# A change to a kernel

A Trainium2 kernel in raw Bass. Each change is traced through the code before it is run; then its result is given, and at the end why.

## The inputs

From the reference program:

~~~python
kernel_name = 'mk_seq_postln_d2_jaxref_r8_6aff57'
~~~

The reference program's inputs, by name, type and shape:

~~~text
L0_attn_x: float32 [2, 512, 512]
L0_attn_codes_attn: int32 [4, 512, 512]
L0_attn_scales_attn: float32 [4, 512, 8]
L0_attn_codes_gu: int32 [2, 1792, 512]
L0_attn_scales_gu: float32 [2, 1792, 8]
L0_attn_codes_down: int32 [512, 1792]
L0_attn_scales_down: float32 [512, 28]
L0_attn_lora_A_h: float32 [6, 16, 512]
L0_attn_lora_A_down: float32 [16, 1792]
L0_attn_lora_B_attn: float32 [4, 512, 16]
L0_attn_lora_B_gu: float32 [2, 1792, 16]
L0_attn_lora_B_down: float32 [512, 16]
L0_ffn_codes: int32 [512, 512]
L0_ffn_absmax: float32 [512, 8]
L0_ffn_lora_A: float32 [64, 512]
L0_ffn_lora_B: float32 [512, 64]
L1_attn_Wqkv: float32 [512, 384]
L1_attn_bqkv: float32 [384]
L1_attn_Wo: float32 [128, 512]
L1_attn_bo: float32 [512]
L1_ffn_A: float32 [64, 16, 512]
L1_ffn_B: float32 [64, 512, 16]
L1_ffn_Wr: float32 [64, 512]
~~~

## The kernel

This version passes the check below. Parts that the changes do not touch are left out, as marked.

~~~python
from contextlib import ExitStack
import concourse.bass as bass
from concourse import mybir
P = 128
H = 512
KT = H // P
TOK = 1024
TT = TOK // P
SEQ = 512
NB = TOK // SEQ
TPB = SEQ // P
FF = 1792
NF = FF // P
QB = 64
RANK = 16
FFN_RANK = 64
HD = 128
EXPERTS, TOPK, ERANK = 64, 16, 16
ER = EXPERTS * ERANK
# ... lines 20 to 34 left out
       0.7229568362236023, 1.0]
def line(sign, a, b):
    slope = sign * (NF4[b] - NF4[a]) / (b - a)
# ... lines 38 to 44 stand in the diff
    chunks += [("g", 0), ("u", 0), ("g", 1), ("u", 1), ("d", 0)]
# ... lines 46 to 52 stand in the diff
SPLIT = [c for c in CHUNKS if c[0] not in "qk"]
SCALED = [c for c in CHUNKS if c[0] not in "qkv"]
RING_CODES = 3
RING_W = 3
RING_PLANE = 3
RING_H = 5
RING_GU = 2
RING_LN = 4
def vector_order():
    order = []
    def lut(c):
        j = CHUNKS.index(c)
        order.append(("lut", c))
        if j and CHUNKS[j - 1] in SPLIT:
# ... lines 67 to 112 stand in the diff
    gi = len(GROUPS) - 1
    for r in range(TT + 6):
        if r < TT:
            order += [("down", gi, t) for t in range(2 * r, min(2 * r + 2, TT))]
            order.append(("stat", 0, r))
# ... lines 118 to 124 left out
        if 0 <= r - 4 < TT:
            order.append(("norm", 1, r - 4))
        if 0 <= r - 5 < TT:
            order.append(("turn", 1, r - 5))
    for b in range(NB):
        order += [("qkv", b), ("vturn", b)]
# ... lines 131 to 147 stand in the diff
    with ExitStack() as ctx:
        bn6 = ctx.enter_context(nc.sbuf_tensor("bn6", [P, RING_LN, 6], F32))
        mv = ctx.enter_context(nc.sbuf_tensor("mv", [P, RING_LN, 2], F32))
# ... lines 151 to 156 stand in the diff
        def sem(name):
            return ctx.enter_context(nc.semaphore(name))
        code = at("code", 0, [P, RING_CODES, 512], I32)
        scale = at("scale", 6, [P, RING_CODES, 512])
# ... lines 161 to 163 left out
        act_f = at("act_f", 30, [P, 2, 512])
        xs = at("xs", 34, [P, KT, TOK])
        x_hi = at("x_hi", 50, [P, KT, TOK], F32R)
        x_lo = at("x_lo", 66, [P, KT, TOK], F32R)
        m1_hi = at("m1_hi", 82, [P, KT, H], F32R)
        m1_lo = at("m1_lo", 90, [P, KT, H], F32R)
        h_hi = at("h_hi", 50, [P, RING_H, TOK], F32R)
        h_lo = at("h_lo", 70, [P, RING_H, TOK], F32R)
# ... lines 172 to 181 stand in the diff
        p4 = at("p4", 141, [P, TOK], F32R)
        a4_hi = at("a4_hi", 205, [P, KT, P], F32R)
        x1_hi = at("x1_hi", 146, [P, KT, TOK], F32R)
        x1_lo = at("x1_lo", 162, [P, KT, TOK], F32R)
        gu_hi = at("gu_hi", 178, [P, RING_GU, 2, KT, P], F32R)
        gu_lo = at("gu_lo", 186, [P, RING_GU, 2, KT, P], F32R)
# ... lines 188 to 190 left out
        lb_qkv = at("lb_qkv", 192, [3 * RANK, 512])
        bu4 = at("bu4", 194, [P, FF], F32R)
        la_d = at("la_d", 201, [P, 512])
# ... lines 194 to 209 stand in the diff
        eb_lo = at("eb_lo", 130, [P, ER // P, H], F32R)
        wqkv_raw = at("wqkv_raw", 194, [P, KT, 3 * HD])
        wout_raw = at("wout_raw", 200, [P, H])
        br_qkv = at("br_qkv", 202, [P, 3])
        wqkv_hi = at("wqkv_hi", 82, [P, KT, 3 * HD], F32R)
        wqkv_lo = at("wqkv_lo", 88, [P, KT, 3 * HD], F32R)
        wout_hi = at("wout_hi", 94, [P, H], F32R)
        wout_lo = at("wout_lo", 96, [P, H], F32R)
# ... lines 218 to 221 left out
        k_hi = at("k_hi", 4, [P, SEQ], F32R)
        k_lo = at("k_lo", 6, [P, SEQ], F32R)
        vT = at("vT", 8, [P, SEQ])
        v_hi = at("v_hi", 10, [P, TPB, HD], F32R)
        v_lo = at("v_lo", 12, [P, TPB, HD], F32R)
# ... lines 227 to 234 stand in the diff
        left1 = at("left1", 24, [P, 2, EXPERTS])
        left2 = at("left2", 24.5, [P, 2, EXPERTS])
        gexp = at("gexp", 25, [P, 2, EXPERTS])
        gate = at("gate", 25.5, [P, 2, EXPERTS])
        sc_qkv = at("sc_qkv", 205, [P, 12, H // QB])
# ... lines 240 to 246 left out
        ginv = at("ginv", 26.75, [P, 2])
        bank = [ctx.enter_context(nc.psum_tensor(f"bank{i}", [P, 512], F32)) for i in range(8)]
# ... lines 249 to 254 stand in the diff
        s_ps = bank[6:8]
        oT_ps = bank[3]
        score_ps = bank[2:4]
        hid_ps = bank[6:8]
# ... lines 259 to 261 left out
        x_in = sem("x_in")
        eye_in = sem("eye_in")
        lora_in = sem("lora_in")
        lorad_in = sem("lorad_in")
        loraf_in = sem("loraf_in")
        bgu_in = sem("bgu_in")
        a4_in = sem("a4_in")
# ... lines 269 to 272 left out
        weight_ready = sem("weight_ready")
        lora_ready = sem("lora_ready")
        lora_added = sem("lora_added")
        eye_mid = sem("eye_mid")
        hi_done = sem("hi_done")
        lo_done = sem("lo_done")
        xhi_done = sem("xhi_done")
        xlo_done = sem("xlo_done")
        m1_ready = sem("m1_ready")
        m1_third = sem("m1_third")
        m1_f = sem("m1_f")
        m1hi_done = sem("m1hi_done")
        m1lo_done = sem("m1lo_done")
        x1_ready = sem("x1_ready")
# ... lines 287 to 290 left out
        bprep_done = sem("bprep_done")
# ... lines 292 to 294 left out
        gate_ready = sem("gate_ready")
        unit_ready = sem("unit_ready")
        silu_done = sem("silu_done")
        h_done = sem("h_done")
        hhi_done = sem("hhi_done")
        hlo_done = sem("hlo_done")
# ... lines 301 to 306 stand in the diff
        norm_done = sem("norm_done")
        turn_ready = sem("turn_ready")
# ... lines 309 to 311 left out
        attn_in = sem("attn_in")
        bo_in = sem("bo_in")
        ea_in = sem("ea_in")
        eb_in = sem("eb_in")
        whi_done = sem("whi_done")
        wlo_done = sem("wlo_done")
# ... lines 318 to 341 left out
        V, T = vector_order(), tensor_order()
        TAIL = tail_order()
        def split_no(c):
            return SPLIT.index(c) + 1
# ... lines 346 to 352 stand in the diff
        n = 0
        for x in TAIL:
            if x[0] in ("turn", "vturn", "pturn", "hturn"):
                turn_no[x] = n
                n += 2 if x[0] == "hturn" else 1
# ... lines 358 to 367 left out
        def dest(c):
# ... lines 369 to 376 left out
            if kind == "d":
                return wd_hi[:, k % RING_H, :], wd_lo[:, k % RING_H, :]
            return wff_hi[:, k, :], wff_lo[:, k, :]
        def shaped(c, w):
            return w.rearrange("p (k o) -> p k o", k=KT) if c[0] in "gu" else w
# ... lines 382 to 404 stand in the diff
                if c in SCALED:
                    i = SCALED.index(c)
                    if i >= RING_CODES:
                        before = CHUNKS.index(SCALED[i - RING_CODES])
                        sp.wait_ge(weight_ready, before + 1)
                    src = scales[i].unsqueeze(1).to_broadcast([2, QB, 512])
                    for g in range(2):
# ... lines 412 to 431 stand in the diff
                sp.dma_start(out[t * P:(t + 1) * P, :], rows[:, t, :]).then_inc(out_done, 16)
            sp.wait_ge(out_done, 16 * TT)
# ... lines 434 to 439 stand in the diff
                if kind == "lut":
                    c = item[1]
                    j = CHUNKS.index(c)
                    w = wf[:, j % RING_W, :]
                    pool.wait_ge(lut_step, 6 * (j + 1))
                    if j >= RING_W:
                        before = [x for x in CHUNKS[:j - RING_W + 1] if x in SPLIT]
                        if before:
                            pool.wait_ge(lo_done, split_no(before[-1]))
                        pool.wait_ge(weight_ready, j)
                    pool.tensor_tensor(w, halves[:, j % 2, 0, :], halves[:, j % 2, 1, :],
                                       ALU.subtract).then_inc(diff_done, 1)
                    pool.wait_ge(diff_done, j + 1)
                    done = mult_done if c[0] in "kv" else weight_ready
                    mults += c[0] in "kv"
                    if c in SCALED:
                        i = SCALED.index(c)
                        pool.wait_ge(scale_in[i % RING_CODES], 32 * (i // RING_CODES + 1))
                        pool.tensor_tensor(w, w, scale[:, i % RING_CODES, :], ALU.mult).then_inc(done, 1)
                    else:
# ... lines 460 to 462 left out
                        pool.tensor_tensor(wv, wv, sv.to_broadcast([P, H // QB, QB]), ALU.mult)\
                            .then_inc(done, 1)
                    if c[0] in "kv":
                        pool.wait_ge(mult_done, mults)
                        pool.wait_ge(weight_ready, j)
                        pool.tensor_tensor(w, w, wf[:, (j - 1) % RING_W, :], ALU.add)\
                            .then_inc(weight_ready, 1)
                elif kind == "split":
                    c = item[1]
                    hi, lo = dest(c)
# ... lines 473 to 484 stand in the diff
                    pool.wait_ge(neg_half_set, 1)
                    pool.wait_ge(var_ready, i + 1)
# ... lines 487 to 499 left out
        def _(act):
            act.dma_start(sc_qkv[:, :, :], scales_qkv).then_inc(sqkv_in, 16)
            act.dma_start(ident[:, :], eye).then_inc(eye_in, 16)
            act.dma_start(la_o[:, :], loA_o).then_inc(lora_in, 16)
# ... lines 504 to 514 stand in the diff
                kind = item[0]
                if kind == "lut":
                    c = item[1]
                    j = CHUNKS.index(c)
# ... lines 519 to 523 left out
                    for i, (slope, start, func) in enumerate(steps):
# ... lines 525 to 527 left out
                        nc.scalar.activation(plane[m % RING_PLANE][:, :], src, func, bias=float(start),
                                             scale=float(slope)).then_inc(plane_ready, 1)
                elif kind == "split":
                    c = item[1]
                    j = CHUNKS.index(c)
                    hi, _ = dest(c)
                    act.wait_ge(weight_ready, j + 1)
                    if c in MERGED:
                        act.wait_ge(lora_added, MERGED.index(c) + 1)
                    if c[0] in "gu" and c[1] == 1:
                        act.wait_ge(lora_ready, 2 * KT)
                    if c[0] in "gu" and c[1] >= RING_GU:
                        act.wait_ge(unit_ready, 2 * (c[1] - RING_GU) + 2)
                    if c[0] == "d" and c[1] == 0:
                        act.wait_ge(m1_ready, KT)
                    if c[0] == "d" and c[1] == RING_H - 1:
                        act.wait_ge(p_ready, NB)
# ... lines 545 to 559 stand in the diff
                    act.wait_ge(x1_ready, n + 1)
                    copy(x1_hi[:, o, b * SEQ:(b + 1) * SEQ], mm_ps[n % 4][:, :], x1hi_done)
# ... lines 562 to 568 stand in the diff
                elif kind == "p":
# ... lines 570 to 596 stand in the diff
                    L, t = item[1:]
                    i = turn_no[item]
                    hi = xa_hi if L == 0 else xb_hi
                    act.wait_ge(turn_ready, i + 1)
                    if L == 0:
                        act.wait_ge(lo_done, len(SPLIT))
                    if L == 1:
                        act.wait_ge(down_ready, TT * len(GROUPS))
                    if L == 2:
# ... lines 606 to 612 stand in the diff
                    act.wait_ge(ffn_ready, TT)
                    if b:
                        act.wait_ge(s_ready, TPB * b)
                        act.wait_ge(turn_ready, turn_no[("vturn", b - 1)] + 1)
                    for m, dst in enumerate((q_hi, k_hi, vT)):
# ... lines 618 to 643 left out
                elif kind == "ot":
                    b = item[1]
                    act.wait_ge(oT_ready, b + 1)
                    if b:
                        act.wait_ge(wo_ready, TPB * b)
# ... lines 649 to 656 left out
                elif kind == "hturn":
                    t, i = item[1], turn_no[item]
                    for c in range(2):
                        act.wait_ge(turn_ready, i + c + 1)
                        if t >= 2 and c == 0:
# ... lines 662 to 667 stand in the diff
                last = None
                for i, (ah, al, bh, bl) in enumerate(terms):
                    for n, (a, b) in enumerate(((ah, bh), (ah, bl), (al, bh))):
                        last = nc.tensor.matmul(ps, a, b, start=start and i == 0 and n == 0,
                                                stop=stop and i == len(terms) - 1 and n == 2)
                return last
            def lora(c):
                i = MERGED.index(c)
                if i:
                    pe.wait_ge(lora_added, i)
                kind, k = c
                if kind == "o":
                    a, b = la_o[:, k * P:(k + 1) * P], lb_o[:, :]
                elif kind == "v":
                    a, b = lb_qkv[:, k * P:(k + 1) * P], la_qkv[:, :]
                elif kind == "d":
                    pe.wait_ge(lorad_in, 32)
                    r = slice(32 * (k // 4), 32 * (k // 4) + RANK)
                    a, b = la_d[r, (k % 4) * P:(k % 4 + 1) * P], lb_d[r, :]
                else:
                    pe.wait_ge(loraf_in, 32)
# ... lines 689 to 702 stand in the diff
            pe.wait_ge(xlo_done, 2 * KT)
            for n in range(NB * KT):
                b, o = n // KT, n % KT
                if n >= 4:
                    pe.wait_ge(x1hi_done, n - 3)
                    pe.wait_ge(xs_done, n - 3)
# ... lines 709 to 715 stand in the diff
                pe.wait_ge(xs_done, NB * KT)
# ... lines 717 to 750 stand in the diff
                pe.wait_ge(lo_done, split_no(("d", last_f)))
                tk = slice(t * P, (t + 1) * P)
                ps = down_bank(gi, t)
                last = product(ps[:, :], [(h_hi[:, f % RING_H, tk], h_lo[:, f % RING_H, tk],
                                           wd_hi[:, f % RING_H, :], wd_lo[:, f % RING_H, :])
                                          for f in GROUPS[gi]], stop=gi > 0)
                if gi == 0:
                    pe.wait_ge(eye_in, 16)
                    for k in range(KT):
                        last = nc.tensor.matmul(ps[:, k * P:(k + 1) * P], xs[:, k, tk], ident[:, :],
                                                start=False, stop=k == KT - 1)
                last.then_inc(down_ready, 1)
# ... lines 763 to 774 stand in the diff
                return last
            def turn_free(i):
# ... lines 777 to 780 left out
            def rows_wait(i):
                if i < 2:
                    pe.wait_ge(h_done, 2 * NF)
                    pe.wait_ge(down_added, TT * (len(GROUPS) - 1))
# ... lines 785 to 787 left out
            for item in TAIL:
# ... lines 789 to 791 left out
                elif kind == "turn":
# ... lines 793 to 796 left out
                    turn(turn_ps[i % 2], rows[:, t, :]).then_inc(turn_ready, 1)
                elif kind == "ffn":
                    t = item[1]
                    rows_wait(rows_no[item])
                    pe.wait_ge(turnlo_done, turn_no[("turn", 0, t)] + 1)
                    pe.wait_ge(turnhi_done, turn_no[("turn", 0, t)] + 1)
                    pe.wait_ge(hi_done, len(SPLIT))
                    pe.wait_ge(lo_done, len(SPLIT))
                    tk = slice(t * P, (t + 1) * P)
                    product(rows_ps[rows_no[item] % 2][:, :],
                            [(xa_hi[:, k, tk], xa_lo[:, k, tk], wff_hi[:, k, :], wff_lo[:, k, :])
                             for k in range(KT)]).then_inc(ffn_ready, 1)
# ... lines 809 to 815 stand in the diff
                        pe.wait_ge(exp_done, TPB * b)
                        pe.wait_ge(qkvhi_done, 3 * b)
                    tk = slice(b * SEQ, (b + 1) * SEQ)
                    for m in range(3):
                        cut = slice(m * HD, (m + 1) * HD)
# ... lines 821 to 823 left out
                elif kind == "vturn":
# ... lines 825 to 827 left out
                    turn(turn_ps[i % 2], vT).then_inc(turn_ready, 1)
# ... lines 829 to 854 left out
                elif kind == "wo":
# ... lines 856 to 861 left out
                    product(rows_ps[rows_no[item] % 2][:, :],
                            [(oT_hi[:, cut], oT_lo[:, cut], wout_hi[:, :], wout_lo[:, :])]).then_inc(wo_ready, 1)
                elif kind == "score":
# ... lines 865 to 868 left out
                    pe.wait_ge(attn_in, 64)
                    if t < 2:
                        pe.wait_ge(oTlo_done, NB)
                        pe.wait_ge(qkvhi_done, 3 * NB)
                    else:
                        pe.wait_ge(gate_done, t - 1)
                    tk = slice(t * P, (t + 1) * P)
                    for n, (part, k) in enumerate((part, k) for part in (xb_hi, xb_lo) for k in range(KT)):
                        last = nc.tensor.matmul(score_ps[t % 2][:, 0:EXPERTS], part[:, k, tk].bitcast(F32),
                                                wr[:, k, :], start=n == 0, stop=n == 2 * KT - 1)
                    last.then_inc(score_ready, 1)
                elif kind == "h":
# ... lines 881 to 886 stand in the diff
                        cut = slice(c * 512, (c + 1) * 512)
                        product(hid_ps[c][:, :], [(xb_hi[:, k, tk], xb_lo[:, k, tk], ea_hi[:, k, cut], ea_lo[:, k, cut])
                                                  for k in range(KT)]).then_inc(hid_ready, 1)
                elif kind == "hturn":
                    t, i = item[1], turn_no[item]
                    for c in range(2):
                        turn_free(i + c)
                        pe.wait_ge(hg_done, 2 * t + c + 1)
                        turn(turn_ps[(i + c) % 2], hg[:, t % 2, c * 512:(c + 1) * 512]).then_inc(turn_ready, 1)
                elif kind == "mix":
# ... lines 897 to 901 left out
                    pe.wait_ge(wlo_done, len(late_weights()))
                    product(rows_ps[rows_no[item] % 2][:, :],
                            [(hgT_hi[:, t % 2, m, :], hgT_lo[:, t % 2, m, :], eb_hi[:, m, :], eb_lo[:, m, :])
                             for m in range(ER // P)]).then_inc(mix_ready, 1)
        @block.vector
        def _(dve):
            eye_mids = 0
            bn_steps = 0
            def low(dst, src, hi, done):
                nc.vector.tensor_tensor(dst, src, hi.bitcast(F32), ALU.subtract).then_inc(done, 1)
            for item in V:
                kind = item[0]
                if kind == "lut":
                    c = item[1]
                    j = CHUNKS.index(c)
                    src = code[:, j % RING_CODES, :]
                    dve.wait_ge(codes_in[j % RING_CODES], 16 * (j // RING_CODES + 1))
                    for i in range(6):
                        m, side = 6 * j + i, i % 2
                        lines = (UPPER, LOWER)[side]
                        ps, acc = plane[m % RING_PLANE][:, :], half[:, side, :]
# ... lines 923 to 934 left out
                elif kind == "split" and item[1] in MERGED:
# ... lines 936 to 938 left out
                    dve.wait_ge(weight_ready, j + 1)
                    dve.wait_ge(lora_ready, i + 1)
                    if c[0] != "f":
                        nc.vector.tensor_tensor(w, lora_ps[:, :], w, ALU.add).then_inc(lora_added, 1)
                    else:
# ... lines 944 to 948 left out
                        nc.vector.tensor_tensor(d, d, ident[:, :], ALU.add).then_inc(lora_added, 1)
                elif kind == "xsplit":
                    k, b = item[1] // NB, item[1] % NB
                    tk = slice(b * SEQ, (b + 1) * SEQ)
                    dve.wait_ge(xhi_done, item[1] + 1)
# ... lines 954 to 970 stand in the diff
                    tk = slice(b * SEQ, (b + 1) * SEQ)
                    dve.wait_ge(x1hi_done, n + 1)
                    dve.wait_ge(xlo_done, 2 * KT)
                    low(x1_lo[:, o, tk], mm_ps[n % 4][:, :], x1_hi[:, o, tk], x1lo_done)
                    nc.vector.tensor_tensor(xs[:, o, tk], mm_ps[n % 4][:, :], xs[:, o, tk], ALU.add)\
# ... lines 976 to 1006 stand in the diff
                        nc.vector.tensor_tensor(rows[:, t, :], down_bank(gi, t)[:, :], rows[:, t, :], ALU.add)\
                            .then_inc(down_added, 1)
            for item in TAIL:
                kind = item[0]
                if kind == "down":
                    gi, t = item[1:]
                    n = gi * TT + t
                    dve.wait_ge(down_ready, n + 1)
                    dve.wait_ge(down_added, (gi - 1) * TT + t + 1)
                    nc.vector.tensor_tensor(rows[:, t, :], down_bank(gi, t)[:, :], rows[:, t, :], ALU.add)\
                        .then_inc(down_added, 1)
# ... lines 1018 to 1031 left out
                        nc.vector.scalar_tensor_tensor(src, rows_ps[rows_no[("mix", t)] % 2][:, :], EXPERT_SCALE,
                                                       src, ALU.mult, ALU.add).then_inc(res_done, 1)
# ... lines 1034 to 1158 left out
    for kind, k in CHUNKS:
        cut, blk = slice(k * P, (k + 1) * P), slice(2 * k, 2 * k + 2)
# ... lines 1161 to 1163 left out
        elif kind in "qkv":
            codes.append(ca["qkv".index(kind)][cut])
        elif kind in "gu":
# ... lines 1167 to 1181 left out
    la_d = np.zeros((P, 512), np.float32)
    lb_d = np.zeros((P, 512), np.float32)
# ... lines 1184 to 1196 left out
        loA_gu=tiles(A4.T), loB_gu=np.stack(B4, 1), loA_d=la_d, loB_d=lb_d,
        loA_f=np.asarray(a["L0_ffn_lora_A"]), loB_f=np.asarray(a["L0_ffn_lora_B"]).T,
# ... lines 1199 to 1201 left out
        ex_A=tiles(eA.reshape(ER, H).T),
# ... lines 1203 to 1217 left out
~~~

## The check

Each version is built for the chip and then run in the instruction-level simulator with its race detector on. The run must end, and the outputs must be finite and agree with the reference within bounds. A version can fail by a data race, a semaphore race, a deadlock, NaN or inf, wrong values, a read of memory that it has not written, or a refusal by the build. The simulator fills memory that was never written with NaN and refuses most reads of bytes that still belong to an earlier tile.

## Change 1, to the kernel above

~~~diff
--- before.py
+++ after.py
@@ -38,7 +38,8 @@
     return slope, sign * NF4[a] - slope * a
 UPPER = [line(1, 8, 9), line(1, 10, 11), line(1, 12, 13), line(1, 14, 15)]
 LOWER = [line(-1, 6, 5), line(-1, 4, 3), line(-1, 2, 1), (1.5 * (NF4[0] - NF4[1]), -NF4[0])]
-GROUPS = [range(0, 4), range(4, 8), range(8, 11), range(11, 14)]
+GROUPS = [range(f, f + 2) for f in range(0, NF, 2)]
+FFN_AT = {5 + 2 * k: k for k in range(KT)}
 def chunk_list():
     chunks = [("o", k) for k in range(KT)]
     chunks += [(m, k) for k in range(KT) for m in ("q", "k", "v")]
@@ -46,7 +47,8 @@
     for f in range(1, NF):
         chunks += [("g", f + 1), ("u", f + 1)] if f + 1 < NF else []
         chunks += [("d", f)]
-    return chunks + [("f", k) for k in range(KT)]
+        chunks += [("f", FFN_AT[f])] if f in FFN_AT else []
+    return chunks
 CHUNKS = chunk_list()
 NJ = len(CHUNKS)
 MERGED = [c for c in CHUNKS if c[0] in "ovdf"]
@@ -67,46 +69,52 @@
             order.append(("split", CHUNKS[j - 1]))
     for j in range(16):
         lut(CHUNKS[j])
+    order.extend(("xsplit", i) for i in range(KT))
     lut(("g", 0))
-    order.extend(("m1", i) for i in range(2))
-    order.extend(("xsplit", i) for i in range(2 * KT))
-    order.extend(("m1", i) for i in range(2, KT))
+    order.extend(("m1", i) for i in range(KT))
+    order.extend(("xsplit", i) for i in range(KT, 2 * KT))
     lut(("u", 0))
-    order.extend(("x1", n) for n in range(2))
+    order.extend(("x1", n) for n in range(3))
+    order.append(("bprep", 0))
     lut(("g", 1))
-    order.extend(("x1", n) for n in range(2, 4))
+    order.extend(("x1", n) for n in range(3, 6))
     lut(("u", 1))
-    order.append(("bprep", 0))
-    order.extend(("x1", n) for n in range(4, 8))
+    order.extend(("x1", n) for n in range(6, 8))
     order.extend(("p", b) for b in range(NB))
     for f in range(NF):
-        luts = [("g", f + 1), ("u", f + 1)] if 1 <= f < NF - 1 else []
-        due = [gi for gi in range(len(GROUPS) - 1) if GROUPS[gi][-1] + 1 == f - 1]
-        downs = [("down", due[0], t) for t in range(TT)] if due else []
-        for c in luts:
-            order.extend(downs[:3])
-            del downs[:3]
-            lut(c)
-        order.extend(downs)
-        if f < NF - 1:
-            order.append(("unit", 2 * f))
-            lut(("d", f))
-        else:
-            lut(("d", f))
-            order.append(("unit", 2 * f))
-        order.append(("unit", 2 * f + 1))
-    for k in range(KT):
-        lut(("f", k))
+        downs = downs_beside(f)
+        ahead = [("g", f + 1), ("u", f + 1)] if 1 <= f < NF - 1 else [None, None]
+        for b, c in enumerate(ahead):
+            if c:
+                lut(c)
+            elif f == NF - 1 and b == 0:
+                lut(("d", f))
+            order.append(("silu", 2 * f + b))
+            order.extend(downs[2 * b:2 * b + 1])
+            if b and f < NF - 1:
+                lut(("d", f))
+            if b and f in FFN_AT:
+                lut(("f", FFN_AT[f]))
+            order.append(("h", 2 * f + b))
+            order.extend(downs[2 * b + 1:2 * b + 2])
     order.append(("split", CHUNKS[-1]))
     return order
+def downs_beside(f):
+    g = f // 2 - 1
+    return [("down", g, t) for t in range(4 * (f % 2), 4 * (f % 2) + 4)] if g >= 0 else []
 def tensor_order():
     order = []
     for f in range(NF):
-        order.append(("lora", ("d", f)))
-        order += [("unit", 2 * f), ("unit", 2 * f + 1)]
-        for gi in range(len(GROUPS) - 1):
-            if GROUPS[gi][-1] + 1 == f:
-                order += [("down", gi, t) for t in range(TT)]
+        downs = downs_beside(f)
+        for b in range(NB):
+            order.append(("gate", 2 * f + b))
+            order.extend(downs[2 * b:2 * b + 1])
+            order.append(("up", 2 * f + b))
+            order.extend(downs[2 * b + 1:2 * b + 2])
+            if b == 0:
+                order.append(("lora", ("d", f)))
+            elif f in FFN_AT:
+                order.append(("lora", ("f", FFN_AT[f])))
     return order
 def tail_order():
     order = []
@@ -131,17 +139,21 @@
         order += [("s", b, 0), ("s", b, 1), ("pturn", b, 0), ("s", b, 2), ("pturn", b, 1), ("s", b, 3),
                   ("pturn", b, 2), ("pturn", b, 3), ("ot", b)]
         order += [("wo", TPB * b + i) for i in range(TPB)]
-    for r in range(TT + 5):
+    for r in range(TT + 6):
         if r < TT:
             order.append(("stat", 2, r))
         if 0 <= r - 1 < TT:
             order.append(("norm", 2, r - 1))
         if 0 <= r - 2 < TT:
-            order += [("turn", 2, r - 2), ("score", r - 2), ("h", r - 2)]
+            order.append(("turn", 2, r - 2))
+        if 0 <= r - 4 < TT:
+            order.append(("hturn", r - 4))
         if 0 <= r - 3 < TT:
-            order += [("hturn", r - 3), ("mix", r - 3), ("stat", 3, r - 3)]
+            order += [("score", r - 3), ("h", r - 3)]
         if 0 <= r - 4 < TT:
-            order.append(("norm", 3, r - 4))
+            order += [("mix", r - 4), ("stat", 3, r - 4)]
+        if 0 <= r - 5 < TT:
+            order.append(("norm", 3, r - 5))
     return order
 def build(nc, codes, scales, scales_qkv, eye, xT, loA_o, loB_o, loA_qkv, loB_qkv, loA_gu, loB_gu,
           loA_d, loB_d, loA_f, loB_f, w_qkv, b_qkv, w_o, b_o, ex_A, ex_B, w_r, out):
@@ -151,6 +163,7 @@
         veps = ctx.enter_context(nc.sbuf_tensor("veps", [P, RING_LN], F32))
         rstd = ctx.enter_context(nc.sbuf_tensor("rstd", [P, RING_LN], F32))
         neg_half = ctx.enter_context(nc.sbuf_tensor("neg_half", [P, 1], F32))
+        low_rows = ctx.enter_context(nc.sbuf_tensor("low_rows", [P, 1], F32))
         base = (nc.sbuf_base + 63) // 64 * 64
         def at(name, kb, shape, dt=F32):
             return nc.alloc_sbuf_tensor_at(name, shape, dt, offset=base + int(kb * 1024))
@@ -172,10 +185,10 @@
         rows = at("rows", 98, [P, TT, H])
         bgu_raw = at("bgu_raw", 98, [P, 2, FF])
         a4_raw = at("a4_raw", 112, [P, KT, P])
-        wq_hi = at("wq_hi", 114, [P, KT, H], F32R)
-        wq_lo = at("wq_lo", 122, [P, KT, H], F32R)
-        wo_hi = at("wo_hi", 130, [P, KT, H], F32R)
-        wo_lo = at("wo_lo", 138, [P, KT, H], F32R)
+        wq_hi = at("wq_hi", 146, [P, KT, H], F32R)
+        wq_lo = at("wq_lo", 154, [P, KT, H], F32R)
+        wo_hi = at("wo_hi", 162, [P, KT, H], F32R)
+        wo_lo = at("wo_lo", 170, [P, KT, H], F32R)
         wd_hi = at("wd_hi", 114, [P, RING_H, H], F32R)
         wd_lo = at("wd_lo", 124, [P, RING_H, H], F32R)
         bg4 = at("bg4", 134, [P, FF], F32R)
@@ -194,16 +207,16 @@
         lb_d = at("lb_d", 203, [P, 512])
         a4_lo = at("a4_lo", 132, [P, KT, P], F32R)
         ident = at("ident", 207, [P, P])
-        la_f = at("la_f", 141, [FFN_RANK, 512])
-        lb_f = at("lb_f", 143, [FFN_RANK, 512])
-        wff_hi = at("wff_hi", 146, [P, KT, H], F32R)
-        wff_lo = at("wff_lo", 154, [P, KT, H], F32R)
+        la_f = at("la_f", 90, [FFN_RANK, 512])
+        lb_f = at("lb_f", 92, [FFN_RANK, 512])
+        wff_hi = at("wff_hi", 34, [P, KT, H], F32R)
+        wff_lo = at("wff_lo", 42, [P, KT, H], F32R)
         xa_hi = at("xa_hi", 0, [P, KT, TOK], F32R)
         xa_lo = at("xa_lo", 16, [P, KT, TOK], F32R)
         xb_hi = at("xb_hi", 50, [P, KT, TOK], F32R)
         xb_lo = at("xb_lo", 66, [P, KT, TOK], F32R)
-        ea_raw = at("ea_raw", 34, [P, KT, ER])
-        eb_raw = at("eb_raw", 34, [P, ER // P, H])
+        ea_raw = at("ea_raw", 146, [P, KT, ER])
+        eb_raw = at("eb_raw", 146, [P, ER // P, H])
         ea_hi = at("ea_hi", 162, [P, KT, ER], F32R)
         ea_lo = at("ea_lo", 178, [P, KT, ER], F32R)
         eb_hi = at("eb_hi", 114, [P, ER // P, H], F32R)
@@ -227,8 +240,8 @@
         oT_hi = at("oT_hi", 14, [P, SEQ], F32R)
         oT_lo = at("oT_lo", 16, [P, SEQ], F32R)
         prob = at("prob", 18, [P, 2, SEQ])
-        pT_hi = at("pT_hi", 146, [P, TPB, SEQ], F32R)
-        pT_lo = at("pT_lo", 154, [P, TPB, SEQ], F32R)
+        pT_hi = at("pT_hi", 34, [P, TPB, SEQ], F32R)
+        pT_lo = at("pT_lo", 42, [P, TPB, SEQ], F32R)
         hg = at("hg", 0, [P, 2, ER])
         hgT_hi = at("hgT_hi", 8, [P, 2, ER // P, P], F32R)
         hgT_lo = at("hgT_lo", 16, [P, 2, ER // P, P], F32R)
@@ -249,6 +262,7 @@
         plane = bank[0:RING_PLANE]
         lora_ps = bank[3]
         mm_ps = bank[4:8]
+        unit_ps = bank[4:7]
         turn_ps = bank[0:2]
         rows_ps = bank[4:6]
         qkv_ps = [bank[6], bank[7], bank[2]]
@@ -301,6 +315,7 @@
         down_ready = sem("down_ready")
         down_added = sem("down_added")
         neg_half_set = sem("neg_half_set")
+        low_rows_set = sem("low_rows_set")
         bn_step = sem("bn_step")
         var_ready = sem("var_ready")
         rstd_ready = sem("rstd_ready")
@@ -346,7 +361,7 @@
         def group_of(f):
             return next(i for i, g in enumerate(GROUPS) if f in g)
         def down_bank(gi, t):
-            return mm_ps[t % 4] if gi < len(GROUPS) - 1 else mm_ps[2 + t % 2]
+            return bank[7] if gi < len(GROUPS) - 1 else bank[7 - t % 2]
         def slot_free_down(f):
             return TT * (group_of(f - RING_H) + 1)
         turn_no = {}
@@ -382,23 +397,36 @@
         def late_weights():
             pieces = []
             for k in range(KT):
+                pieces.append((wqkv_raw[:, k, :], wqkv_hi[:, k, :], wqkv_lo[:, k, :], attn_in, 64))
+            pieces.append((wout_raw[:, :], wout_hi[:, :], wout_lo[:, :], attn_in, 64))
+            for k in range(KT):
                 for h in range(ER // 512):
                     cut = slice(h * 512, (h + 1) * 512)
                     pieces.append((ea_raw[:, k, cut], ea_hi[:, k, cut], ea_lo[:, k, cut], ea_in, 16))
-            for k in range(KT):
-                pieces.append((wqkv_raw[:, k, :], wqkv_hi[:, k, :], wqkv_lo[:, k, :], attn_in, 64))
-            pieces.append((wout_raw[:, :], wout_hi[:, :], wout_lo[:, :], attn_in, 64))
             for m in range(ER // P):
                 pieces.append((eb_raw[:, m, :], eb_hi[:, m, :], eb_lo[:, m, :], eb_in, 16))
             return pieces
         N_EA, N_ATTN = KT * (ER // 512), KT + 1
-        late_at = {None: range(N_EA), ("turn", 0, 3): range(N_EA, N_EA + N_ATTN),
-                   ("turn", 1, 2): range(N_EA + N_ATTN, len(late_weights()))}
+        late_at = {x: n for n, x in enumerate([("turn", 0, t) for t in range(3, TT)]
+                                              + [("turn", 1, t) for t in range(TT)]
+                                              + [("s", b, q) for b in range(NB) for q in range(TPB)])}
         block = ctx.enter_context(nc.Block())
         @block.sync
         def _(sp):
             for j, c in enumerate(CHUNKS):
                 s = j % RING_CODES
+                if c == ("o", 3):
+                    sp.dma_start(xs[:, :, :], xT).then_inc(x_in, 16)
+                if c == ("k", 1):
+                    sp.dma_start(bgu_raw[:, :, :], loB_gu).then_inc(bgu_in, 16)
+                    sp.dma_start(a4_raw[:, :, :], loA_gu).then_inc(a4_in, 16)
+                if c == ("k", 2):
+                    sp.dma_start(la_d[:, :], loA_d).then_inc(lorad_in, 16)
+                    sp.dma_start(lb_d[:, :], loB_d).then_inc(lorad_in, 16)
+                if c == ("g", 3):
+                    sp.wait_ge(x1_ready, NB * KT)
+                    sp.dma_start(la_f[:, :], loA_f).then_inc(loraf_in, 16)
+                    sp.dma_start(lb_f[:, :], loB_f).then_inc(loraf_in, 16)
                 if j >= RING_CODES:
                     sp.wait_ge(lut_step, 6 * (j - RING_CODES + 1))
                 sp.dma_start(code[:, s, :], codes[j]).then_inc(codes_in[s], 16)
@@ -412,20 +440,17 @@
                         sp.dma_start(scale[g * QB:(g + 1) * QB, i % RING_CODES, :],
                                      src[g]).then_inc(scale_in[i % RING_CODES], 16)
             sp.wait_ge(unit_ready, 2 * NF)
-            sp.dma_start(la_f[:, :], loA_f).then_inc(loraf_in, 16)
-            sp.dma_start(lb_f[:, :], loB_f).then_inc(loraf_in, 16)
-            sp.wait_ge(down_ready, TT)
-            sp.dma_start(ea_raw[:, :, :], ex_A).then_inc(ea_in, 16)
-            sp.wait_ge(lora_ready, MERGED.index(("d", NF - 1)) + 1)
+            sp.wait_ge(lora_ready, len(MERGED))
             sp.dma_start(wqkv_raw[:, :, :], w_qkv).then_inc(attn_in, 16)
             sp.dma_start(wout_raw[:, :], w_o).then_inc(attn_in, 16)
             sp.dma_start(br_qkv[:, :], b_qkv).then_inc(attn_in, 16)
             sp.dma_start(wr[:, :, :], w_r).then_inc(attn_in, 16)
+            sp.dma_start(ea_raw[:, :, :], ex_A).then_inc(ea_in, 16)
             sp.wait_ge(hhi_done, 2 * NF)
             sp.wait_ge(hlo_done, 2 * NF)
             sp.dma_start(bo_rows[:, :], b_o.to_broadcast([P, H])).then_inc(bo_in, 16)
-            sp.wait_ge(whi_done, N_EA)
-            sp.wait_ge(wlo_done, N_EA)
+            sp.wait_ge(whi_done, N_ATTN + N_EA)
+            sp.wait_ge(wlo_done, N_ATTN + N_EA)
             sp.dma_start(eb_raw[:, :, :], ex_B).then_inc(eb_in, 16)
             for t in range(TT):
                 sp.wait_ge(norm_done, norm_no[(3, t)] + 1)
@@ -434,6 +459,8 @@
         @block.gpsimd
         def _(pool):
             pool.memset(neg_half[:, :], -0.5).then_inc(neg_half_set, 1)
+            for g in range(4):
+                pool.memset(low_rows[32 * g:32 * g + 32, :], -float(g % 2)).then_inc(low_rows_set, 1)
             mults = 0
             for item in V:
                 kind = item[0]
@@ -473,12 +500,18 @@
                     pool.wait_ge(hi_done, split_no(c))
                     w = wf[:, CHUNKS.index(c) % RING_W, :]
                     pool.tensor_tensor(lo, shaped(c, w), hi.bitcast(F32), ALU.subtract).then_inc(lo_done, 1)
+                elif kind == "h":
+                    n = item[1]
+                    f, b = n // NB, n % NB
+                    hs = slice(b * SEQ, (b + 1) * SEQ)
+                    pool.wait_ge(hhi_done, n + 1)
+                    pool.tensor_tensor(h_lo[:, f % RING_H, hs], act_f[:, n % 2, :],
+                                       h_hi[:, f % RING_H, hs].bitcast(F32), ALU.subtract).then_inc(hlo_done, 1)
             def late(item):
-                for n in late_at.get(item, ()):
-                    raw, hi, lo, _, _ = late_weights()[n]
-                    pool.wait_ge(whi_done, n + 1)
+                if item in late_at:
+                    raw, hi, lo, _, _ = late_weights()[late_at[item]]
+                    pool.wait_ge(whi_done, late_at[item] + 1)
                     pool.tensor_tensor(lo, raw, hi.bitcast(F32), ALU.subtract).then_inc(wlo_done, 1)
-            late(None)
             for item in TAIL:
                 if item[0] == "stat":
                     i = stat_no[item[1:]]
@@ -504,11 +537,6 @@
             act.dma_start(lb_o[:, :], loB_o).then_inc(lora_in, 16)
             act.dma_start(la_qkv[:, :], loA_qkv).then_inc(lora_in, 16)
             act.dma_start(lb_qkv[:, :], loB_qkv).then_inc(lora_in, 16)
-            act.dma_start(xs[:, :, :], xT).then_inc(x_in, 16)
-            act.dma_start(la_d[:, :], loA_d).then_inc(lorad_in, 16)
-            act.dma_start(lb_d[:, :], loB_d).then_inc(lorad_in, 16)
-            act.dma_start(bgu_raw[:, :, :], loB_gu).then_inc(bgu_in, 16)
-            act.dma_start(a4_raw[:, :, :], loA_gu).then_inc(a4_in, 16)
             def copy(dst, src, done):
                 nc.scalar.activation(dst, src, ACT.Copy).then_inc(done, 1)
             for item in V:
@@ -545,15 +573,16 @@
                     if c[0] == "d" and c[1] >= RING_H:
                         act.wait_ge(down_ready, slot_free_down(c[1]))
                     if c[0] == "f":
-                        act.wait_ge(unit_ready, 2 * NF)
+                        act.wait_ge(down_ready, TT)
                     copy(hi, shaped(c, wf[:, j % RING_W, :]), hi_done)
                 elif kind == "xsplit":
                     k, b = item[1] // NB, item[1] % NB
                     act.wait_ge(x_in, 16)
                     copy(x_hi[:, k, b * SEQ:(b + 1) * SEQ], xs[:, k, b * SEQ:(b + 1) * SEQ], xhi_done)
                 elif kind == "m1":
-                    act.wait_ge(m1_f, item[1] + 1)
-                    copy(m1_hi[:, item[1], :], act_f[:, item[1] % 2, :], m1hi_done)
+                    act.wait_ge(m1_ready, KT)
+                    nc.scalar.activation(m1_hi[:, item[1], :], mm_ps[item[1]][:, :], ACT.Copy, scale=1.0 / 3.0)\
+                        .then_inc(m1hi_done, 1)
                 elif kind == "x1":
                     n = item[1]
                     b, o = n // KT, n % KT
@@ -562,7 +591,7 @@
                 elif kind == "bprep":
                     act.wait_ge(bgu_in, 16)
                     act.wait_ge(a4_in, 16)
-                    act.wait_ge(m1_ready, KT)
+                    act.wait_ge(weight_ready, 16)
                     copy(bg4[:, :], bgu_raw[:, 0, :], bprep_hi)
                     copy(bu4[:, :], bgu_raw[:, 1, :], bprep_hi)
                     copy(a4_hi[:, :, :], a4_raw[:, :, :], bprep_hi)
@@ -570,27 +599,27 @@
                     b = item[1]
                     act.wait_ge(p_ready, b + 1)
                     copy(p4[:, b * SEQ:(b + 1) * SEQ], mm_ps[b][:, :], phi_done)
-                elif kind == "unit":
+                elif kind == "silu":
                     n = item[1]
-                    f, b = n // NB, n % NB
                     act.wait_ge(gate_ready, n + 1)
                     if n >= 2:
                         act.wait_ge(hlo_done, n - 1)
-                    nc.scalar.activation(act_f[:, n % 2, :], mm_ps[2 * (n % 2)][:, :], ACT.Silu)\
+                    nc.scalar.activation(act_f[:, n % 2, :], unit_ps[2 * n % 3][:, :], ACT.Silu)\
                         .then_inc(silu_done, 1)
+                elif kind == "h":
+                    n = item[1]
+                    f, b = n // NB, n % NB
                     act.wait_ge(h_done, n + 1)
                     if f >= RING_H:
                         act.wait_ge(down_ready, slot_free_down(f))
                     copy(h_hi[:, f % RING_H, b * SEQ:(b + 1) * SEQ], act_f[:, n % 2, :], hhi_done)
             def late(item):
-                for n in late_at.get(item, ()):
-                    raw, hi, lo, arrived, count = late_weights()[n]
+                if item in late_at:
+                    raw, hi, lo, arrived, count = late_weights()[late_at[item]]
                     act.wait_ge(arrived, count)
                     act.wait_ge(unit_ready, 2 * NF)
-                    if item:
-                        act.wait_ge(down_ready, TT * len(GROUPS))
+                    act.wait_ge(down_ready, TT * len(GROUPS))
                     copy(hi, raw, whi_done)
-            late(None)
             for item in TAIL:
                 kind = item[0]
                 if kind == "turn":
@@ -606,7 +635,6 @@
                         act.wait_ge(qkv_ready, 3 * NB)
                     copy(hi[:, :, t * P:(t + 1) * P],
                          turn_ps[i % 2][:, :].rearrange("p (k c) -> p k c", k=KT), turnhi_done)
-                    late(item)
                 elif kind == "qkv":
                     b = item[1]
                     act.wait_ge(attn_in, 64)
@@ -662,6 +690,7 @@
                             act.wait_ge(mix_ready, t - 1)
                         copy(hgT_hi[:, t % 2, c * 4:(c + 1) * 4, :],
                              turn_ps[(i + c) % 2][:, :].rearrange("p (k c) -> p k c", k=4), turnhi_done)
+                late(item)
         @block.tensor
         def _(pe):
             def product(ps, terms, start=True, stop=True):
@@ -689,14 +718,24 @@
                     a, b = la_f[:, k * P:(k + 1) * P], lb_f[:, :]
                 nc.tensor.matmul(lora_ps[:, :], a, b, start=True, stop=True).then_inc(lora_ready, 1)
             pe.wait_ge(lora_in, 64)
-            for c in MERGED[:2 * KT]:
+            for c in MERGED[:KT + 1]:
                 lora(c)
-            pe.wait_ge(hi_done, split_no(("v", KT - 1)))
-            pe.wait_ge(lo_done, split_no(("v", KT - 1)))
-            for i in range(KT):
-                cut = slice(i * P, (i + 1) * P)
-                product(mm_ps[i][:, :], [(wq_hi[:, k, cut], wq_lo[:, k, cut], wo_hi[:, k, :], wo_lo[:, k, :])
-                                         for k in range(KT)]).then_inc(m1_ready, 1)
+            pe.wait_ge(eye_in, 16)
+            for k in range(KT):
+                pe.wait_ge(hi_done, split_no(("v", k)))
+                pe.wait_ge(lo_done, split_no(("v", k)))
+                for i in range(KT):
+                    cut = slice(i * P, (i + 1) * P)
+                    last = product(mm_ps[i][:, :], [(wq_hi[:, k, cut], wq_lo[:, k, cut],
+                                                     wo_hi[:, k, :], wo_lo[:, k, :])],
+                                   start=k == 0, stop=k == KT - 1)
+                    if k == 0:
+                        for _ in range(3):
+                            nc.tensor.matmul(mm_ps[i][:, cut], ident[:, :], ident[:, :], start=False, stop=False)
+                    if k == KT - 1:
+                        last.then_inc(m1_ready, 1)
+                if k < KT - 1:
+                    lora(("v", k + 1))
             pe.wait_ge(m1hi_done, KT)
             pe.wait_ge(m1lo_done, KT)
             pe.wait_ge(xhi_done, 2 * KT)
@@ -709,7 +748,7 @@
                 cut, tk = slice(o * P, (o + 1) * P), slice(b * SEQ, (b + 1) * SEQ)
                 product(mm_ps[n % 4][:, :], [(m1_hi[:, k, cut], m1_lo[:, k, cut], x_hi[:, k, tk], x_lo[:, k, tk])
                                              for k in range(KT)]).then_inc(x1_ready, 1)
-            pe.wait_ge(bprep_done, 5)
+            pe.wait_ge(bprep_done, 3)
             for b in range(NB):
                 pe.wait_ge(x1hi_done, NB * KT)
                 pe.wait_ge(x1lo_done, NB * KT)
@@ -717,34 +756,33 @@
                 tk = slice(b * SEQ, (b + 1) * SEQ)
                 product(mm_ps[b][:, :], [(a4_hi[:, k, :], a4_lo[:, k, :], x1_hi[:, k, tk], x1_lo[:, k, tk])
                                          for k in range(KT)]).then_inc(p_ready, 1)
-            def unit(n):
+            def unit(n, g):
                 f, b = n // NB, n % NB
+                m = 2 * n + g
                 tk = slice(b * SEQ, (b + 1) * SEQ)
-                if n < 2:
+                if m < 3:
                     pe.wait_ge(phi_done, NB)
                     pe.wait_ge(plo_done, NB)
+                elif g == 0:
+                    pe.wait_ge(h_done, n - 1)
                 else:
-                    pe.wait_ge(h_done, n - 1)
-                downs = sum(1 for x in T[:T.index(("unit", n))] if x[0] == "down")
-                if downs:
-                    pe.wait_ge(down_added, downs)
-                s = f % RING_GU
-                for g, b4, done in ((0, bg4, gate_ready), (1, bu4, unit_ready)):
-                    pe.wait_ge(hi_done, split_no(("gu"[g], f)))
-                    pe.wait_ge(lo_done, split_no(("gu"[g], f)))
-                    ps = mm_ps[2 * (n % 2) + g][:, :]
-                    product(ps, [(gu_hi[:, s, g, k, :], gu_lo[:, s, g, k, :], x1_hi[:, k, tk], x1_lo[:, k, tk])
-                                 for k in range(KT)], stop=False)
-                    nc.tensor.matmul(ps, b4[:, f * P:(f + 1) * P], p4[:, tk], start=False, stop=True)\
-                        .then_inc(done, 1)
+                    pe.wait_ge(silu_done, n)
+                pe.wait_ge(hi_done, split_no(("gu"[g], f)))
+                pe.wait_ge(lo_done, split_no(("gu"[g], f)))
+                s, ps = f % RING_GU, unit_ps[m % 3][:, :]
+                product(ps, [(gu_hi[:, s, g, k, :], gu_lo[:, s, g, k, :], x1_hi[:, k, tk], x1_lo[:, k, tk])
+                             for k in range(KT)], stop=False)
+                nc.tensor.matmul(ps, (bg4, bu4)[g][:, f * P:(f + 1) * P], p4[:, tk], start=False, stop=True)\
+                    .then_inc((gate_ready, unit_ready)[g], 1)
             def down(gi, t):
                 n = gi * TT + t
                 last_f = GROUPS[gi][-1]
-                deep = 4 if gi < len(GROUPS) - 1 else 2
-                if t < deep:
-                    pe.wait_ge(h_done, min(2 * (last_f + 2), 2 * NF))
-                else:
-                    pe.wait_ge(down_added, n - deep + 1)
+                if gi == len(GROUPS) - 1 and t == 1:
+                    pe.wait_ge(h_done, 2 * NF)
+                elif gi == len(GROUPS) - 1 and t > 1:
+                    pe.wait_ge(down_added, n - 1)
+                elif n:
+                    pe.wait_ge(down_added, n)
                 pe.wait_ge(hhi_done, 2 * last_f + 2)
                 pe.wait_ge(hlo_done, 2 * last_f + 2)
                 pe.wait_ge(hi_done, split_no(("d", last_f)))
@@ -763,12 +801,10 @@
             for item in T:
                 if item[0] == "lora":
                     lora(item[1])
-                elif item[0] == "unit":
-                    unit(item[1])
+                elif item[0] == "down":
+                    down(item[1], item[2])
                 else:
-                    down(item[1], item[2])
-            for k in range(KT):
-                lora(("f", k))
+                    unit(item[1], item[0] == "up")
             def turn(ps, src):
                 for k in range(4):
                     last = nc.tensor.transpose(ps[:, k * P:(k + 1) * P], src[:, k * P:(k + 1) * P], ident[:, :])
@@ -809,7 +845,7 @@
                 elif kind == "qkv":
                     b = item[1]
                     pe.wait_ge(turnlo_done, turn_no[("turn", 1, TPB * b + TPB - 1)] + 1)
-                    pe.wait_ge(wlo_done, N_EA + N_ATTN)
+                    pe.wait_ge(wlo_done, N_ATTN)
                     pe.wait_ge(down_added, TT * len(GROUPS))
                     pe.wait_ge(lut_step, 6 * NJ)
                     if b:
@@ -881,6 +917,7 @@
                     t = item[1]
                     tk = slice(t * P, (t + 1) * P)
                     pe.wait_ge(exp_done, TT)
+                    pe.wait_ge(wlo_done, N_ATTN + N_EA)
                     for c in range(2):
                         if t:
                             pe.wait_ge(hg_done, 2 * (t - 1) + c + 1)
@@ -954,17 +991,10 @@
                     low(x_lo[:, k, tk], xs[:, k, tk], x_hi[:, k, tk], xlo_done)
                 elif kind == "m1":
                     i = item[1]
-                    dve.wait_ge(m1_ready, i + 1)
-                    dve.wait_ge(eye_in, 16)
-                    if i >= 2:
-                        dve.wait_ge(m1lo_done, i - 1)
-                    f = act_f[:, i % 2, :]
-                    nc.vector.tensor_scalar(f, mm_ps[i][:, :], 1.0 / 3.0, None, ALU.mult).then_inc(m1_third, 1)
-                    dve.wait_ge(m1_third, i + 1)
-                    d = f[:, i * P:(i + 1) * P]
-                    nc.vector.tensor_tensor(d, d, ident[:, :], ALU.add).then_inc(m1_f, 1)
                     dve.wait_ge(m1hi_done, i + 1)
-                    low(m1_lo[:, i, :], f, m1_hi[:, i, :], m1lo_done)
+                    nc.vector.scalar_tensor_tensor(m1_lo[:, i, :], mm_ps[i][:, :], 1.0 / 3.0,
+                                                   m1_hi[:, i, :].bitcast(F32), ALU.mult, ALU.subtract)\
+                        .then_inc(m1lo_done, 1)
                 elif kind == "x1":
                     n = item[1]
                     b, o = n // KT, n % KT
@@ -976,31 +1006,29 @@
                         .then_inc(xs_done, 1)
                 elif kind == "bprep":
                     dve.wait_ge(bprep_hi, 3)
+                    dve.wait_ge(low_rows_set, 4)
                     for g, b4 in enumerate((bg4, bu4)):
-                        for r in (32, 96):
-                            low(b4[r:r + 32, :], bgu_raw[r:r + 32, g, :], b4[r:r + 32, :], bprep_done)
+                        nc.vector.scalar_tensor_tensor(b4[:, :], b4[:, :].bitcast(F32), low_rows[:, :],
+                                                       bgu_raw[:, g, :], ALU.mult, ALU.add)\
+                            .then_inc(bprep_done, 1)
                     low(a4_lo[:, :, :], a4_raw[:, :, :], a4_hi[:, :, :], bprep_done)
                 elif kind == "p":
                     b = item[1]
                     tk = slice(b * SEQ, (b + 1) * SEQ)
                     dve.wait_ge(phi_done, b + 1)
                     low(p4[64:128, tk], mm_ps[b][64:128, :], p4[64:128, tk], plo_done)
-                elif kind == "unit":
+                elif kind == "h":
                     n = item[1]
-                    f, b = n // NB, n % NB
-                    tk = slice(b * SEQ, (b + 1) * SEQ)
                     a = act_f[:, n % 2, :]
                     dve.wait_ge(silu_done, n + 1)
                     dve.wait_ge(unit_ready, n + 1)
-                    nc.vector.tensor_tensor(a, a, mm_ps[2 * (n % 2) + 1][:, :], ALU.mult).then_inc(h_done, 1)
-                    dve.wait_ge(hhi_done, n + 1)
-                    low(h_lo[:, f % RING_H, tk], a, h_hi[:, f % RING_H, tk], hlo_done)
+                    nc.vector.tensor_tensor(a, a, unit_ps[(2 * n + 1) % 3][:, :], ALU.mult).then_inc(h_done, 1)
                 elif kind == "down":
                     gi, t = item[1:]
                     n = gi * TT + t
                     dve.wait_ge(down_ready, n + 1)
                     if gi == 0:
-                        dve.wait_ge(bprep_done, 5)
+                        dve.wait_ge(bprep_done, 3)
                         nc.vector.tensor_copy(rows[:, t, :], down_bank(gi, t)[:, :]).then_inc(down_added, 1)
                     else:
                         dve.wait_ge(down_added, (gi - 1) * TT + t + 1)
~~~

### Trace

1. Hunks in order.
- `GROUPS` becomes 7 pairs; `FFN_AT` = {5:0, 7:1, 9:2, 11:3}; the "f" chunks move among the "d" chunks.
- `vector_order` splits units into "silu"/"h"; `tensor_order` into "gate"/"up"; four downs run beside each f from f=2 on.
- The last tail loop shifts its offsets.
- New `low_rows`, `low_rows_set`.
- Moves (KiB): wq/wo 146–178, la_f/lb_f 90–94, wff 34–50, ea_raw/eb_raw 146–162, pT 34–50.
- `unit_ps` = banks 4–6; downs use bank 7, the last group banks 7/6.
- `late_weights`: attention pieces 0–4, EA 5–12, EB 13–20; `late_at` gives one piece per item.
- Five loads and la_f/lb_f move into the SP loop.
- Pool takes h_lo; m1 and bprep are rewritten; PE waits `wlo_done` 5 and 13.

2. Moved buffers: is any written while an older tenant is live?
- wq/wo under x1_hi/x1_lo: `act.wait_ge(x1_ready, n + 1)` follows the m1 matmuls. The Trainium skill, "PSUM — Partial Sum Buffer", states that matmuls complete in program order.
- la_f/lb_f over m1_lo (90–98): `sp.wait_ge(x1_ready, NB * KT)`.
- wff over xs: `act.wait_ge(down_ready, TT)`; the group-0 downs are the last readers of xs; wff_lo follows `hi_done`.
- ea_raw over x1_hi, wqkv_raw over bu4, wout_raw over la_d: `unit_ready` 28 and `lora_ready` len(MERGED).
- eb_raw over ea_raw: `whi_done`/`wlo_done` 13 count all thirteen earlier pieces in any order.
- a4_hi over sc_qkv (205): `weight_ready` 16.
None is exposed.

3. m1. For k=0 each bank gets `start=True`, then three ident·ident matmuls without start add 3I on columns `cut`; the scale 1/3 leaves I. ACT reads bank 4+i after `m1_ready` 4, DVE reads it after `m1hi_done` i+1, so the two are never in one bank together. `lora(("v", k+1))` waits `lora_added` 5+k, already given by the split of v_k. Eight loras in all, matching `lora_ready, 2 * KT`.

4. bprep. `low_rows` is −0, −1, −0, −1 by quadrant. Rows 0–31 get hi·(−0)+raw, written as F32R; rows 32–63 get raw−hi. Two such instructions plus a4_lo make 3, equal to both `bprep_done` waits. All operands are SBUF from partition 0.

5. Unit banks, m = 2n+g. Gate n reuses the bank of up n−2: `h_done, n - 1`. Up n reuses that of gate n−1: `silu_done, n`. For n=1, g=1, m=3 lands in bank 4 after silu 0. The last use of bank 6 is m=53, covered by `h_done` 28 before down(6,1). Bank 7 waits `down_added, n` up to down(6,0), then `down_added, n - 1`. act_f slot n%2 waits `hlo_done, n - 1`, now incremented by Pool. The rings hold.

6. Can the main loop cycle? down(0,0) at f=2 needs split d1, placed at lut g3 at the head of f=2. At f=7 `slot_free_down` = 16, issued by f=5. lora f0 at the end of f=5 waits the d5 add, placed at lut f0. At f=12 down(5,0) needs d11, split at lut f3. Every wait points backwards.

7. Do the `late_at` numbers follow TAIL order? ("turn",1,0) stands at r=5 (`r - 5`). ("turn",0,7) cannot precede stat 0,7 at r=7. So piece 5 is emitted before piece 4, and `whi_done`/`wlo_done` counts no longer equal piece numbers. Lines 118–124, which fix the offsets of norm 0, turn 0, ffn and stat 1, are left out. The printed chain has stat 0 at r, norm 1 at r−4. With turn 0 at r−2 the ACT order is: r5 pieces 0, 5; r6 pieces 1, 6; r7 pieces 2, 7; r8 pieces 3, 8; r9 pieces 4, 9.

8. Pool at ("turn",1,0) runs `pool.wait_ge(whi_done, late_at[item] + 1)` = 6. ACT has given 2 there. The sixth increment comes after ACT's copy of ("turn",1,2) at r=7, two rounds ahead. Pool holds meanwhile and cannot execute its r=6 "stat" items (`pool.wait_ge(var_ready, i + 1)` and the rstd after it). So norm 0,6 cannot finish while Pool holds. For ACT to reach r=7, PE must issue turn 0,5, the ffn items before it and turn 1,2, with each `ffn` t waiting `turnlo_done` of turn 0,t.
- If Pool performs norms, norm 0,5 (r=6) never runs, turn 0,5 never issues, and `whi_done` stops at 4.
- If ACT performs norms, it blocks on norm 0,6 before turn 0,5, again at 4.
- If ffn 5 shares round 7 with turn 0,5, PE waits for the DVE low half of turn 0,5, queued behind norm 0,6; turn 1,2 never issues and the count stops at 5.
- Only with norms on DVE and ffn a round after its turn does the count reach 6; the waits 7, 8, 9 then clear likewise.
The owner of "norm" lies in omitted lines. The printed wait is forward-pointing in every case; the old table waited only on copies of the same item.

9. Coverage if step 8 clears. Piece 1 is the third copy but Pool waits only 2; the earlier wait of 6 covers it, and 7, 8, 9 cover pieces 2, 3, 4. PE's `wlo_done, N_ATTN` = 5 is met by pieces 0, 5, 1, 6, 2, before wqkv_lo[:,3] (seventh) and wout_lo (ninth). What remains is the chain through turn 1,7 and a later Pool rstd instruction. The Trainium skill, "TensorE: Matmul & The Clock Gate", calls GPSIMD per-core strict FIFO, which favours that chain, yet no wait names these writes. A race report here is possible, and lies later than step 8.

10. Last tail loop. hturn t follows h t by one round and precedes mix t; ACT's `mix_ready, t - 1` refers to an earlier round; r runs to 13, so norm 3,7 at r=12 is included. "h" gains `wlo_done` 13. The eight "s" items carry pieces 13–20, giving the 21 that mix needs, provided Pool calls `late` on them in omitted lines.

11. Weighing. Steps 2–6 and 10 close. The one defect is the mismatch of piece numbers and emission order. Its first effect is Pool's wait for `whi_done` 6 at ("turn",1,0), which stalls the rstd work that the norm, turn and copy chain needs; three of the four arrangements close a cycle. Second ranks the short `wlo_done` 5 before qkv, and a narrow path to a pass remains. The forecast is a deadlock in the first tail loop.

Verdict before the run: it deadlocks (chance of passing: 27 in 100).

### Result

The version failed with a data race.

~~~text
RaceCondition: Serialization hazard (Pool instruction with Q7 core 2 writing SBUF partitions 32-47 then Pool instruction with Q7 core 0 writing SBUF partitions 32-47): the earlier instruction is Pool instruction #5 and engine Pool is only synchronized with Pool instructions through #4 when the current instruction issues; two Q7 cores both reading, or both writing, the same 16 SBUF partitions at the same time can corrupt data and hang the Pool engine (seen on trn2 hardware). Make the Pool engine wait for the earlier instruction's completion before it issues the current one.
Earlier instruction:
I-449 :  PL Memset out=[dt.float32@neg_half_set:[[1, 128], [1, 1]]] mode=Const constant=3204448256  update:S[neg_half_set]++1
Current instruction:
I-451 :  PL Memset out=[dt.float32@low_rows_set+32:[[1, 32], [1, 1]]] mode=Const constant=3212836864  update:S[low_rows_set]++1
~~~

## Trying a fix

I-449, Pool instruction #5, is the `neg_half` memset over 128 partitions, so Q7 core 2 writes partitions 32-47. I-451 is the added `pool.memset(low_rows[32 * g:32 * g + 32, :], ...)` with g=1. Cores are counted from its start partition, 32, so core 0 writes 32-47. Nothing waits between them: Pool is synchronized only through #4. The g=0 memset keeps the usual mapping, but g=2 and g=3 repeat the slip. The same clash stands on the far side of the loop, where a 128-partition `tensor_tensor` follows after `lut_step`, which does not count these memsets. This repair supplies two completion waits on Pool: `neg_half_set` 1 before the loop and `low_rows_set` 4 after it. The four memsets write disjoint partitions and need none between them.

~~~diff
--- before.py
+++ after.py
@@ -460,6 +460,8 @@
         def _(pool):
             pool.memset(neg_half[:, :], -0.5).then_inc(neg_half_set, 1)
+            pool.wait_ge(neg_half_set, 1)
             for g in range(4):
                 pool.memset(low_rows[32 * g:32 * g + 32, :], -float(g % 2)).then_inc(low_rows_set, 1)
+            pool.wait_ge(low_rows_set, 4)
             mults = 0
             for item in V:
~~~

Both waits are met by Pool's own earlier memsets, so they cannot deadlock, and every change of core mapping now has a completion wait. The counts 1 and 4 equal the increments, and no buffer moves. The main risk is a hidden second fault: `late_at` numbers pieces out of TAIL order, so Pool may wait for `whi_done` 6 too early. Whether that closes a cycle likely depends on which engine owns the norms, in left-out lines. A pass is somewhat more likely than not. Chance of passing: 60 in 100.

The patched version passed the check.

The run confirms that the two added waits remove the reported hazard. The patched version was not run on a chip. It cures the fault and keeps the memsets on Pool. The closing wait, on the far side of the loop, was not tested alone. The forecast's "every change of core mapping now has a completion wait" is false: none stands between the four memsets, whose partitions are disjoint.

## Why change 1 failed

The deciding rule comes from the message: two Q7 cores must not both write, or both read, the same 16 partitions at once, even in different tensors. The Trainium skill, "GPSIMD Engine Reference", agrees that consecutive Pool instructions are no barrier between cores. Before the change, the `neg_half` memset had no neighbour in the printed lines with a start above partition 0, so each core kept its own partitions from one instruction to the next.

The trace in hindsight. Step 1 listed "New `low_rows`, `low_rows_set`", and step 4 checked only the values: "`low_rows` is −0, −1, −0, −1 by quadrant". No step looked at the memsets' neighbours on Pool, although the printed loop shows slices that start at partitions 32, 64 and 96 directly after a 128-partition memset. Step 9 cited per-core FIFO order but never applied it here.

Step 7's out-of-order piece numbers are real. Step 11's forecast of a deadlock, with "three of the four arrangements close a cycle", rested on guesses about omitted lines. Its "The one defect is the mismatch of piece numbers and emission order" is false: the mismatch stands in the patched version, and the defect is the unsynchronised memsets of `low_rows`, although step 11 wrote "Steps 2–6 and 10 close".

The patched version keeps `late_at`, `pool.wait_ge(whi_done, late_at[item] + 1)` and `pe.wait_ge(wlo_done, N_ATTN)` unchanged, and its run ended and passed. So neither step 8's cycle nor step 9's possible race appeared in the simulator.

To carry over. When a change adds a Pool compute instruction, compare its start partition with those of the Pool instructions before and after it that no wait for the earlier one's completion separates from it. Where different cores would both read, or both write, the same 16 partitions, the later instruction needs a wait for the earlier one's completion, even when the tensors differ.
